# First full raw-Bass version of the fused pre-LN block: MQA causal attention with bf16-split scores plus the quantised ternary FFN, software-pipelined over 16 batches

A Trainium2 kernel in raw Bass, reviewed for correctness before it was run.

## The reference

~~~python
import numpy as np
import jax
import jax.numpy as jnp
def _softmax(x, axis=-1):
    return jax.nn.softmax(x, axis=axis)
def _gelu(x):
    return jax.nn.gelu(x, approximate=True)
def _silu(x):
    return jax.nn.silu(x)
def _sigmoid(x):
    return jax.nn.sigmoid(x)
def _layernorm(x, axis=-1, eps=1e-05):
    m = jnp.mean(x, axis=axis, keepdims=True)
    v = jnp.var(x, axis=axis, keepdims=True)
    return (x - m) / jnp.sqrt(v + eps)
def _scatter_add(tgt, idx, src, axis=0):
    return tgt.at[idx].add(src)
def _segment_sum(src, seg, n):
    return jax.ops.segment_sum(src, seg, n)
kernel_name = 'mk_seq_preln_d1_jaxref_r8_85ff47'
def setup_inputs(seed: int=0):
    np.random.seed(seed)
    _w = jnp.asarray
    def _L0_attn_setup():
        import jax, jax.numpy as jnp
        import numpy as np
        N_EMBD = 128
        N_HEAD = 16
        HEAD_DIM = N_EMBD // N_HEAD
        LATENT_DIM = N_EMBD // 2
        B, T = (4, 256)
        key = jax.random.key(seed)
        ks = jax.random.split(key, 5)
        def init(k, fan_in, fan_out):
            bound = 1.0 / np.sqrt(fan_in)
            return jax.random.uniform(k, (fan_in, fan_out), jnp.float32, -bound, bound)
        return {'x': jax.random.normal(ks[0], (B, T, N_EMBD), jnp.float32), 'Wc_down': init(ks[1], N_EMBD, LATENT_DIM), 'Wq_up': init(ks[2], LATENT_DIM, N_EMBD), 'Wkv_up': init(ks[3], LATENT_DIM, 2 * HEAD_DIM), 'Wc_proj': init(ks[4], N_EMBD, N_EMBD)}
    _L0_attn_in = _L0_attn_setup()
    def _L0_ffn_setup():
        import jax, jax.numpy as jnp
        import numpy as np
        B, S, D_IN, D_OUT = (16, 512, 128, 128)
        ACT_BITS = 8
        QB = float(2 ** (ACT_BITS - 1) - 1)
        key = jax.random.key(seed)
        k1, k2, k3 = jax.random.split(key, 3)
        x = jax.random.normal(k1, (B, S, D_IN), dtype=jnp.float32)
        ternary_weight = jax.random.randint(k2, (D_OUT, D_IN), 0, 3, dtype=jnp.int32)
        bias = jax.random.normal(k3, (D_OUT,), dtype=jnp.float32)
        act_scale = (jnp.max(jnp.abs(x)) / QB).astype(jnp.float32)
        return {'x': x, 'ternary_weight': ternary_weight, 'bias': bias, 'act_scale': act_scale}
    _L0_ffn_in = _L0_ffn_setup()
    _d = {'L0_attn_x': _L0_attn_in['x'], 'L0_attn_Wc_down': _L0_attn_in['Wc_down'], 'L0_attn_Wq_up': _L0_attn_in['Wq_up'], 'L0_attn_Wkv_up': _L0_attn_in['Wkv_up'], 'L0_attn_Wc_proj': _L0_attn_in['Wc_proj'], 'L0_ffn_ternary_weight': _L0_ffn_in['ternary_weight'], 'L0_ffn_bias': _L0_ffn_in['bias'], 'L0_ffn_act_scale': _L0_ffn_in['act_scale']}
    _x0 = _d['L0_attn_x']
    _d['L0_attn_x'] = jax.random.normal(jax.random.fold_in(jax.random.key(seed), 1), (16, 512, 128), dtype=_x0.dtype)
    del _x0
    return _d
def reference(L0_attn_x, L0_attn_Wc_down, L0_attn_Wq_up, L0_attn_Wkv_up, L0_attn_Wc_proj, L0_ffn_ternary_weight, L0_ffn_bias, L0_ffn_act_scale):
    def _L0_attn_ref(x, Wc_down, Wq_up, Wkv_up, Wc_proj):
        import jax, jax.numpy as jnp
        import numpy as np
        N_EMBD = 128
        N_HEAD = 16
        HEAD_DIM = N_EMBD // N_HEAD
        LATENT_DIM = N_EMBD // 2
        B, T = (4, 256)
        Bsz, Tlen, C = x.shape
        latent = x @ Wc_down
        q = (latent @ Wq_up).reshape(Bsz, Tlen, N_HEAD, HEAD_DIM)
        kv = latent @ Wkv_up
        k, v = (kv[..., :HEAD_DIM], kv[..., HEAD_DIM:])
        scale = 1.0 / np.sqrt(HEAD_DIM)
        att = jnp.einsum('bthd,bsd->bhts', q, k) * scale
        causal = jnp.tril(jnp.ones((Tlen, Tlen), dtype=bool))
        att = jnp.where(causal[None, None], att, -jnp.inf)
        att = jax.nn.softmax(att, axis=-1)
        y = jnp.einsum('bhts,bsd->bthd', att, v).reshape(Bsz, Tlen, C)
        return y @ Wc_proj
    def _L0_ffn_ref(x, ternary_weight, bias, act_scale):
        import jax, jax.numpy as jnp
        import numpy as np
        B, S, D_IN, D_OUT = (16, 512, 128, 128)
        ACT_BITS = 8
        QB = float(2 ** (ACT_BITS - 1) - 1)
        scale = jnp.maximum(act_scale, 1e-05)
        x_int = jnp.clip(jnp.round(x / scale), -QB, QB)
        x_dq = jnp.nan_to_num(x_int * scale, nan=0.0, posinf=10000.0, neginf=-10000.0)
        w = ternary_weight.astype(jnp.float32) - 1.0
        return jnp.einsum('bsi,oi->bso', x_dq, w) + bias
    x = L0_attn_x
    x = x + _L0_attn_ref(_layernorm(x, axis=-1), L0_attn_Wc_down, L0_attn_Wq_up, L0_attn_Wkv_up, L0_attn_Wc_proj)
    x = x + _L0_ffn_ref(_layernorm(x, axis=-1), L0_ffn_ternary_weight, L0_ffn_bias, L0_ffn_act_scale)
    return x
_drawn_inputs = setup_inputs
def setup_inputs(seed=0):
    import zlib
    import numpy as np
    out = dict(_drawn_inputs(seed))
    spreads = {}
    factors = {'L0_attn_Wq_up': 6.241}
    for name, (base, spread) in spreads.items():
        noise = np.random.default_rng([zlib.crc32(name.encode()), seed]).standard_normal(out[name].shape)
        drawn = base * np.exp(spread * noise) if base else spread * noise
        out[name] = jnp.asarray(drawn.astype(out[name].dtype))
    for name, factor in factors.items():
        out[name] = (out[name] * factor).astype(out[name].dtype)
    return out
~~~

## The kernel

A first version; none has passed the check yet.

The kernel runs both residual layers for 16 batches of 512 tokens as a four-stage pipeline: projections, row maxima, scores with exp and PV, then output projection with the FFN. Each turn works on four batches at once, with ring buffers of three. Queries and keys are split into three bf16 parts each, giving 72 contraction rows, so bf16 matmuls reproduce fp32 scores. Extra rows carry the causal mask for the maxima and the negated maximum for the scores. All ordering uses hand-counted semaphores, with turns 3 to 14 inside a hardware loop and the rest unrolled.

~~~python
from contextlib import ExitStack
import concourse.bass as bass
from concourse import mybir
F32 = mybir.dt.float32
BF16 = mybir.dt.bfloat16
I32 = mybir.dt.int32
ALU = mybir.AluOpType
ACT = mybir.ActivationFunctionType
AX_X = mybir.AxisListType.X
NB, T, C = 16, 512, 128
H, D = 16, 8
LATENT = 64
NT = T // 128
PARTS = 3
KQ = PARTS * PARTS * D
GRP = 16
R_MASK = KQ
K_MAX = 96
R_M = 96
K_S = R_M + PARTS
TQ = 8
NTILE = T // TQ
NEG = -1.0e38
SCALE = 1.0 / float(D) ** 0.5
EPS = 1e-5
QB = 127.0
ROUND = 12582912.0
BIGGEST = 3.0e38
RING = 3
HQ = 4
MASKS = 28
CHUNKS = 20
UNITS = 12
SLOTS = UNITS
STEPS = [(g, (2 * g, 2 * g + 1)) for g in range(16)] + [(i // 2, (i,)) for i in range(32, NTILE)]
NSTEP = len(STEPS)
def step_places():
    cost = [len(tiles) * GRP * (g + 1) + 100 for g, tiles in STEPS]
    total, at, out = sum(cost), 0, [[] for _ in range(4 * SLOTS)]
    for k, c in enumerate(cost):
        out[min(4 * SLOTS - 1, int((at + c / 2) * 4 * SLOTS / total))].append(k)
        at += c
    return out
PLACES = step_places()
def has_q(it): return 0 <= it < NB
def has_m(it): return 0 <= it - 1 < NB
def has_b(it): return 0 <= it - 2 < NB
def has_c(it): return 0 <= it - 3 < NB
LAST_TURN = NB + 3
STEADY = (3, NB - 1)
AUX = [("Qtr", has_q), ("Qq", has_q), ("Cproj", has_c), ("Qk", has_q), ("Qv", has_q),
       ("Ctr", has_c), ("Cffn", has_c), ("Msel", has_m)]
def aux_use(it, name):
    if isinstance(it, int):
        before = sum(on(e) for e in range(it) for _, on in AUX)
        for n, on in AUX:
            if n == name:
                return before
            before += on(it)
    start = sum(on(e) for e in range(STEADY[0]) for _, on in AUX)
    return (it - STEADY[0]) * len(AUX) + (start + [n for n, _ in AUX].index(name))
def wait(eng, sem, value):
    if not isinstance(value, int) or value > 0:
        eng.wait_ge(sem, value)
def program(nc, x, w_down, w_q, w_kv, w_proj, w_tern, bias, act_scale, out):
    with ExitStack() as ctx:
        def sb(name, shape, dt):
            return ctx.enter_context(nc.sbuf_tensor(name, shape, dt))
        def sem(name):
            return ctx.enter_context(nc.semaphore(name))
        score_ps = ctx.enter_context(nc.psum_tensor("score_ps", [128, 4, 512], F32))
        pv_ps = ctx.enter_context(nc.psum_tensor("pv_ps", [128, 512], F32))
        max_ps = ctx.enter_context(nc.psum_tensor("max_ps", [128, 2, 512], F32))
        aux_ps = ctx.enter_context(nc.psum_tensor("aux_ps", [128, 512], F32))
        ident = sb("ident", [128, 128], F32)
        ident_b = sb("ident_b", [128, 128], BF16)
        select = sb("select", [128, TQ, 32], BF16)
        half_neg = sb("half_neg", [128, NT], F32)
        part_row = sb("part_row", [1, 2, PARTS, PARTS, D], F32)
        part_col = sb("part_col", [KQ, 2], F32)
        wd_sb = sb("wd_sb", [128, LATENT], F32)
        wdT_sb = sb("wdT_sb", [LATENT, 128], F32)
        wq_sb = sb("wq_sb", [LATENT, C], F32)
        wkv_sb = sb("wkv_sb", [LATENT, 2 * D], F32)
        wdq = sb("wdq", [128, C], F32)
        wdk = sb("wdk", [128, PARTS * PARTS, D], F32)
        wdv = sb("wdv", [128, D], F32)
        wp_sb = sb("wp_sb", [128, C], F32)
        wt_i = sb("wt_i", [128, C], I32)
        wt_b = sb("wt_b", [128, C], BF16)
        wt_T = sb("wt_T", [128, C], BF16)
        bias_sb = sb("bias_sb", [128, C], F32)
        scale_sb = sb("scale_sb", [128, 4], F32)
        xa = sb("xa", [128, RING, NT, C], F32)
        st1 = sb("st1", [128, NT, 6], F32)
        mv1 = sb("mv1", [128, NT, 2], F32)
        ln1 = sb("ln1", [128, 4, NT], F32)
        xn = sb("xn", [128, NT, C], F32)
        xnT = sb("xnT", [128, T], F32)
        q1 = sb("q1", [128, T], BF16)
        q_r = sb("q_r", [128, T], F32)
        q2 = sb("q2", [128, T], BF16)
        q3 = sb("q3", [128, T], BF16)
        k1 = sb("k1", [KQ, T], BF16)
        k_r = sb("k_r", [KQ, T], F32)
        k2 = sb("k2", [KQ, T], BF16)
        kf = sb("kf", [KQ, T], BF16)
        q_rows = [sb(f"q_rows{n}", [128, H, TQ, NTILE], BF16) for n in range(RING)]
        k_rows = [sb(f"k_rows{n}", [128, T], BF16) for n in range(RING)]
        k_mask = [sb(f"k_mask{n}", [128, T], BF16) for n in range(RING)]
        v_ones = [sb(f"v_ones{n}", [128, NT, 32], F32) for n in range(RING)]
        neg_max = sb("neg_max", [128, NTILE], F32)
        m_r = sb("m_r", [128, 2, NTILE], F32)
        m_parts = sb("m_parts", [128, PARTS, NTILE], BF16)
        m_rows = sb("m_rows", [32 * PARTS, T], BF16)
        probs = [sb(f"probs{n}", [128, w], F32) for n, w in enumerate((2048, 2048, 1024))]
        y_raw = sb("y_raw", [128, 2, T], F32)
        y_num = sb("y_num", [128, T], F32)
        y_den = sb("y_den", [128, T], F32)
        y_inv = sb("y_inv", [128, T], F32)
        yT = sb("yT", [128, T], F32)
        xr = sb("xr", [128, NT, C], F32)
        x1 = sb("x1", [128, NT, C], F32)
        x1b = sb("x1b", [128, NT, C], F32)
        st2 = sb("st2", [128, NT, 6], F32)
        mv2 = sb("mv2", [128, NT, 2], F32)
        ln2 = sb("ln2", [128, 5, NT], F32)
        z = sb("z", [128, NT, C], F32)
        z_neg = sb("z_neg", [128, NT, C], F32)
        z_lo = sb("z_lo", [128, NT, C], F32)
        xq = sb("xq", [128, NT, C], BF16)
        xqT = sb("xqT", [128, T], BF16)
        o_sb = sb("o_sb", [128, NT, C], F32)
        w_loaded = sem("w_loaded")
        pool_set = sem("pool_set")
        dve_set = sem("dve_set")
        act_set = sem("act_set")
        pe_set = sem("pe_set")
        part_moved = sem("part_moved")
        x_loaded = sem("x_loaded")
        ln1_stats = sem("ln1_stats")
        ln1_aggr = sem("ln1_aggr")
        ln1_step = sem("ln1_step")
        xn_done = sem("xn_done")
        aux_filled = sem("aux_filled")
        aux_free = sem("aux_free")
        q1_done = sem("q1_done")
        q2_done = sem("q2_done")
        q3_done = sem("q3_done")
        k1_done = sem("k1_done")
        k2_done = sem("k2_done")
        kf_done = sem("kf_done")
        q_moved = sem("q_moved")
        k_moved = sem("k_moved")
        max_ready = sem("max_ready")
        max_done = sem("max_done")
        m_split = sem("m_split")
        m_moved = sem("m_moved")
        score_ready = sem("score_ready")
        exp_done = sem("exp_done")
        masked = sem("masked")
        pv_done = sem("pv_done")
        pv_copied = sem("pv_copied")
        y_moved = [sem(f"y_moved{n}") for n in range(2)]
        inv_done = sem("inv_done")
        y_ready = sem("y_ready")
        xr_loaded = sem("xr_loaded")
        ln2_stats = sem("ln2_stats")
        ln2_aggr = sem("ln2_aggr")
        ln2_step = sem("ln2_step")
        z_step = sem("z_step")
        xq_done = sem("xq_done")
        x1b_done = sem("x1b_done")
        o_stored = sem("o_stored")
        carried = sem("carried")
        N_WEIGHTS = 6 + HQ * 4
        POOL_SET = 10 + 7 * RING
        Y_MOVES = 16 * 2 * 4
        def tokens(dram):
            return dram.rearrange("(n p) c -> p n c", p=128)
        def halves(dram):
            v = dram.rearrange("(i n a) c -> a i n c", n=NT, a=2)
            return v[0], v[1]
        def apart(eng, value):
            if not isinstance(value, int):
                eng.sem_inc(carried, 1)
        def positions(a):
            return a[:, :].rearrange("p (a i) -> p a i", a=TQ)
        def by_position(a):
            return a[:, :].rearrange("p (i a) -> p a i", a=TQ)
        def run_turns(eng, turn):
            for it in range(STEADY[0]):
                turn(it, it % RING)
            with eng.Fori(0, (STEADY[1] - STEADY[0]) // RING) as i:
                for u in range(RING):
                    turn(i * RING + (STEADY[0] + u), (STEADY[0] + u) % RING)
            for it in range(STEADY[1], LAST_TURN):
                turn(it, it % RING)
        def on(it, stage):
            return stage(it) if isinstance(it, int) else True
        block = ctx.enter_context(nc.Block())
        @block.sync
        def _(sp):
            sp.dma_start(xa[:, 0], tokens(x[0])).then_inc(x_loaded, 16)
            sp.dma_start(wd_sb[:, :], w_down).then_inc(w_loaded, 16)
            sp.dma_start(wq_sb[:, :], w_q).then_inc(w_loaded, 16)
            sp.dma_start(wkv_sb[:, :], w_kv).then_inc(w_loaded, 16)
            sp.dma_start(wt_i[:, :], w_tern).then_inc(w_loaded, 16)
            sp.dma_start(bias_sb[:, :], bias.rearrange("(a c) -> a c", a=1).broadcast_to([128, C])).then_inc(w_loaded, 16)
            sp.dma_start(scale_sb[:, 0:1], act_scale.broadcast_to([128, 1])).then_inc(w_loaded, 16)
            for r in range(4):
                for hq in range(HQ):
                    head, row = 4 * hq + r, 32 * r + D * hq
                    sp.dma_start(wp_sb[row:row + D, :], w_proj[D * head:D * head + D, :]).then_inc(w_loaded, 16)
            sp.wait_ge(pool_set, POOL_SET)
            for n in range(2):
                sp.dma_start(part_col[:, n:n + 1], part_row[0:1, n].rearrange("a b c d -> a (b c d)")).then_inc(part_moved, 16)
            def move_y(b, hq):
                wait(sp, pv_copied, b * HQ + (hq + 1))
                if hq == 0:
                    wait(sp, y_ready, b)
                for r in range(4):
                    row = 32 * r + D * hq
                    sp.dma_start(y_num[row:row + D, :], y_raw[32 * r:32 * r + D, hq % 2]).then_inc(y_moved[hq % 2], 16)
                    sp.dma_start(y_den[row:row + D, :], y_raw[32 * r + D:32 * r + 2 * D, hq % 2]).then_inc(y_moved[hq % 2], 16)
            def turn(it, ring):
                if on(it, lambda e: e + 1 < NB):
                    wait(sp, xn_done, (it + 1) * NT)
                    sp.dma_start(xa[:, (ring + 1) % RING], tokens(x[it + 1])).then_inc(x_loaded, 16)
                if on(it, has_c):
                    wait(sp, aux_free, aux_use(it - 1, "Cproj") + 1 if not isinstance(it, int) or it > 3 else 0)
                    for n, half in enumerate(halves(x[it - 3])):
                        sp.dma_start(xr[64 * n:64 * n + 64], half).then_inc(xr_loaded, 16)
                if on(it, has_q):
                    wait(sp, score_ready, (it - 2) * CHUNKS)
                    wait(sp, q3_done, it + 1)
                    for a, part in enumerate((q1, q2, q3)):
                        for c in range(PARTS):
                            row = (a * PARTS + c) * D
                            sp.dma_start(q_rows[ring][row:row + D],
                                         part[:, :]).then_inc(q_moved, 16)
                if on(it, has_b):
                    move_y(it - 2, 0)
                if on(it, has_q):
                    wait(sp, max_ready, (it - 2) * NSTEP)
                    wait(sp, kf_done, it + 1)
                    sp.dma_start(k_rows[ring][0:KQ, :], kf[:, :]).then_inc(k_moved, 16)
                    sp.dma_start(k_mask[ring][0:KQ, :], kf[:, :]).then_inc(k_moved, 16)
                if on(it, has_b):
                    move_y(it - 2, 1)
                    move_y(it - 2, 2)
                if on(it, has_c):
                    wait(sp, aux_free, aux_use(it, "Cffn") + 1)
                    for n, half in enumerate(halves(out[it - 3])):
                        sp.dma_start(half, o_sb[64 * n:64 * n + 64]).then_inc(o_stored, 16)
                if on(it, has_m):
                    wait(sp, aux_free, aux_use(it, "Msel") + 1)
                    for n in range(PARTS):
                        sp.dma_start(q_rows[(ring - 1) % RING][R_M + n:R_M + n + 1],
                                     m_rows[32 * n:32 * n + H, :]).then_inc(m_moved, 16)
                if on(it, has_b):
                    move_y(it - 2, 3)
            run_turns(sp, turn)
            sp.wait_ge(o_stored, 32 * NB)
        @block.tensor
        def _(pe):
            pe.wait_ge(w_loaded, 16 * N_WEIGHTS)
            pe.wait_ge(pool_set, POOL_SET)
            pe.transpose(aux_ps[0:LATENT, 0:128], wd_sb[:, :], ident[:, :]).then_inc(pe_set, 1)
            pe.wait_ge(act_set, 1)
            pe.matmul(aux_ps[:, 0:C], wdT_sb[:, :], wq_sb[:, :].rearrange("l (h d) -> l d h", d=D),
                      start=True, stop=True)
            pe.matmul(aux_ps[:, C:C + 2 * D], wdT_sb[:, :], wkv_sb[:, :], start=True, stop=True).then_inc(pe_set, 1)
            pe.wait_ge(dve_set, RING + 3)
            pe.transpose(pv_ps[:, 0:64].bitcast(BF16), wt_b[:, :], ident_b[:, :]).then_inc(pe_set, 1)
            pe.wait_ge(act_set, 2 + PARTS * PARTS + 2)
            def aux_wait(it, name):
                wait(pe, aux_free, aux_use(it, name))
            def scores(b, ring, unit):
                hq, kind = divmod(unit, 3)
                kr = k_rows[ring]
                def queries(head, j):
                    return q_rows[ring][0:K_S, head, :, 16 * j:NTILE]
                chunk0 = 5 * hq + (0, 2, 4)[kind]
                for n in range(2 if kind < 2 else 1):
                    chunk = chunk0 + n
                    wait(pe, exp_done, b * CHUNKS + (chunk - 1))
                    if unit == 0 and n == 0:
                        wait(pe, m_moved, (b + 1) * 16 * PARTS)
                    half = 2 * (chunk % 2)
                    if kind == 2:
                        for r in range(4):
                            s = pe.matmul(score_ps[:, half + r // 2, 256 * (r % 2):256 * (r % 2) + 256],
                                          kr[0:K_S, 256:384], queries(4 * hq + r, 2), start=True, stop=True)
                    else:
                        for r in (2 * n, 2 * n + 1):
                            bank = score_ps[:, half + r % 2]
                            if kind == 0:
                                s = pe.matmul(bank, kr[0:K_S, 0:128], queries(4 * hq + r, 0), start=True, stop=True)
                            else:
                                bank = bank.rearrange("p (a i) -> p a i", a=TQ)
                                pe.matmul(bank[:, :, 0:48], kr[0:K_S, 128:256], queries(4 * hq + r, 1),
                                          start=True, stop=True)
                                s = pe.matmul(bank[:, :, 48:64], kr[0:K_S, 384:512], queries(4 * hq + r, 3),
                                              start=True, stop=True)
                    s.then_inc(score_ready, 1)
                    yield
            def products(b, ring, unit):
                hq, kind = divmod(unit, 3)
                wait(pe, masked, b * MASKS + (7 * hq + (2, 6, 7)[kind]))
                if kind == 0:
                    wait(pe, pv_copied, b * HQ + hq)
                v, p = v_ones[ring], probs[kind][:, :]
                pieces = {0: [(0, 0, 64)], 1: [(1, 0, 64), (3, 48, 64)], 2: [(2, 0, 32)]}[kind]
                for j, at, pitch in pieces:
                    heads = p.rearrange("p (r a i) -> p r a i", r=4, i=pitch)
                    for r in range(4):
                        rows = pv_ps[32 * r:32 * r + 32, :].rearrange("p (a i) -> p a i", a=TQ)
                        s = pe.matmul(rows[:, :, 16 * j:NTILE], v[:, j, :],
                                      heads[:, r, :, at:at + NTILE - 16 * j],
                                      start=(kind == 0), stop=(kind == 2), skip_group_check=True)
                s.then_inc(pv_done, 1)
            def maxima(b, ring, place):
                for k in PLACES[place]:
                    g, tiles = STEPS[k]
                    wait(pe, max_done, b * NSTEP + (k - 1))
                    if k == 0:
                        wait(pe, q_moved, (b + 1) * 16 * PARTS * PARTS)
                        wait(pe, k_moved, (b + 1) * 32)
                    width = GRP * (g + 1)
                    for n, i in enumerate(tiles):
                        q_tile = q_rows[ring][0:K_MAX].rearrange("p h a i -> p (h a i)")[:, i:H * T:NTILE]
                        at = n * width
                        if g:
                            pe.matmul(max_ps[:, k % 2, at:at + width - GRP], q_tile,
                                      k_rows[ring][0:K_MAX, 0:width - GRP], start=True, stop=True)
                        s = pe.matmul(max_ps[:, k % 2, at + width - GRP:at + width], q_tile,
                                      k_mask[ring][0:K_MAX, width - GRP:width], start=True, stop=True)
                    s.then_inc(max_ready, 1)
            def turn(it, ring):
                q, m, b, c = (on(it, s) for s in (has_q, has_m, has_b, has_c))
                rm, rb = (ring - 1) % RING, (ring - 2) % RING
                for slot in range(SLOTS):
                    steps = scores(it - 2, rb, slot) if b else iter(())
                    next(steps, None)
                    if m:
                        maxima(it - 1, rm, 4 * slot)
                    next(steps, None)
                    next(steps, None)
                    if m:
                        maxima(it - 1, rm, 4 * slot + 1)
                    if slot == 0 and q:
                        wait(pe, xn_done, (it + 1) * NT)
                        aux_wait(it, "Qtr")
                        for n in range(NT):
                            s = pe.transpose(aux_ps[:, 128 * n:128 * n + 128], xn[:, n, :], ident[:, :])
                        s.then_inc(aux_filled, 1)
                    if slot == 1 and q:
                        aux_wait(it, "Qq")
                        pe.matmul(aux_ps[:, :], wdq[:, :], xnT[:, :], start=True, stop=True).then_inc(aux_filled, 1)
                    if slot == 2 and c:
                        wait(pe, y_ready, it - 2)
                        aux_wait(it, "Cproj")
                        for n in range(NT):
                            s = pe.matmul(aux_ps[:, 128 * n:128 * n + 128], yT[:, 128 * n:128 * n + 128], wp_sb[:, :],
                                          start=True, stop=True)
                        s.then_inc(aux_filled, 1)
                    if slot == 3 and q:
                        aux_wait(it, "Qk")
                        pe.matmul(aux_ps[0:KQ, :], wdk[:, :, :].rearrange("c g d -> c (g d)"), xnT[:, :],
                                  start=True, stop=True).then_inc(aux_filled, 1)
                    if slot == 4 and q:
                        aux_wait(it, "Qv")
                        for n in range(NT):
                            s = pe.matmul(aux_ps[:, D * n:D * n + D], xnT[:, 128 * n:128 * n + 128], wdv[:, :],
                                          start=True, stop=True)
                        s.then_inc(aux_filled, 1)
                    if slot == 7 and c:
                        wait(pe, xq_done, it - 2)
                        aux_wait(it, "Ctr")
                        for n in range(NT):
                            s = pe.transpose(aux_ps[:, 64 * n:64 * n + 64].bitcast(BF16), xq[:, n, :], ident_b[:, :])
                        s.then_inc(aux_filled, 1)
                    if slot == 9 and c:
                        aux_wait(it, "Cffn")
                        for n in range(NT):
                            s = pe.matmul(aux_ps[:, 128 * n:128 * n + 128], xqT[:, 128 * n:128 * n + 128], wt_T[:, :],
                                          start=True, stop=True)
                        s.then_inc(aux_filled, 1)
                    if m:
                        maxima(it - 1, rm, 4 * slot + 2)
                    if b and slot:
                        products(it - 2, rb, slot - 1)
                    if m:
                        maxima(it - 1, rm, 4 * slot + 3)
                if m:
                    wait(pe, m_split, it * 5)
                    aux_wait(it, "Msel")
                    for tl in range(TQ):
                        for n in range(PARTS):
                            s = pe.matmul(aux_ps[32 * n:32 * n + 32, NTILE * tl:NTILE * tl + NTILE], select[:, tl, :], m_parts[:, n, :],
                                          start=True, stop=True)
                    s.then_inc(aux_filled, 1)
                if b:
                    products(it - 2, rb, UNITS - 1)
            run_turns(pe, turn)
        @block.scalar
        def _(act):
            act.wait_ge(pe_set, 1)
            act.copy(wdT_sb[:, :], aux_ps[0:LATENT, 0:128]).then_inc(act_set, 1)
            act.wait_ge(pe_set, 2)
            act.copy(wdq[:, :], aux_ps[:, 0:C]).then_inc(act_set, 1)
            for g in range(PARTS * PARTS):
                act.copy(wdk[:, g, :], aux_ps[:, C:C + D]).then_inc(act_set, 1)
            act.copy(wdv[:, :], aux_ps[:, C + D:C + 2 * D]).then_inc(act_set, 1)
            act.wait_ge(pe_set, 3)
            act.copy(wt_T[:, :], pv_ps[:, 0:64].bitcast(BF16)).then_inc(act_set, 1)
            act.wait_ge(part_moved, 32)
            def exps(b, unit):
                hq, kind = divmod(unit, 3)
                for n in range(2 if kind < 2 else 1):
                    chunk = 5 * hq + (0, 2, 4)[kind] + n
                    wait(act, score_ready, b * CHUNKS + (chunk + 1))
                    if n == 0:
                        wait(act, pv_done, b * UNITS + (unit - 2))
                    half = 2 * (chunk % 2)
                    act.activation(probs[kind][:, 1024 * n:1024 * n + 1024],
                                   score_ps[:, half:half + 2].rearrange("p a b -> p (a b)"),
                                   ACT.Exp, scale=SCALE).then_inc(exp_done, 1)
            def copy_products(b, hq):
                wait(act, pv_done, b * UNITS + 3 * (hq + 1))
                wait(act, y_moved[hq % 2], (b * (HQ // 2) + hq // 2) * Y_MOVES)
                act.copy(y_raw[:, hq % 2], pv_ps[:, :]).then_inc(pv_copied, 1)
            def turn(it, ring):
                q, m, b, c = (on(it, s) for s in (has_q, has_m, has_b, has_c))
                for slot in range(SLOTS):
                    if b:
                        exps(it - 2, slot)
                    if slot == 0 and q:
                        wait(act, aux_filled, aux_use(it, "Qtr") + 1)
                        act.copy(xnT[:, :], aux_ps[:, :]).then_inc(aux_free, 1)
                    if slot == 1 and q:
                        wait(act, aux_filled, aux_use(it, "Qq") + 1)
                        wait(act, q_moved, it * 16 * PARTS * PARTS)
                        act.copy(positions(q1), by_position(aux_ps)).then_inc(q1_done, 1)
                    if slot == 3 and q:
                        wait(act, aux_filled, aux_use(it, "Qk") + 1)
                        act.activation(k1[:, :], aux_ps[0:KQ, :], ACT.Copy, scale=part_col[:, 0:1]).then_inc(k1_done, 1)
                    if slot == 7 and c:
                        wait(act, aux_filled, aux_use(it, "Ctr") + 1)
                        act.copy(xqT[:, :], aux_ps[:, 0:256].bitcast(BF16)).then_inc(aux_free, 1)
                    if b and slot % 3 == 0 and slot:
                        copy_products(it - 2, slot // 3 - 1)
                if m:
                    wait(act, aux_filled, aux_use(it, "Msel") + 1)
                    wait(act, m_moved, (it - 1) * 16 * PARTS)
                    act.copy(m_rows[:, :], aux_ps[0:32 * PARTS, :]).then_inc(aux_free, 1)
                if b:
                    copy_products(it - 2, HQ - 1)
            run_turns(act, turn)
        @block.vector
        def _(dve):
            for n in range(RING):
                dve.memset(v_ones[n][:, :, :], 1.0).then_inc(dve_set, 1)
            dve.wait_ge(dve_set, RING)
            dve.wait_ge(w_loaded, 16 * N_WEIGHTS)
            dve.tensor_scalar(scale_sb[:, 1:2], scale_sb[:, 0:1], EPS, None, ALU.max).then_inc(dve_set, 1)
            dve.wait_ge(dve_set, RING + 1)
            dve.reciprocal(scale_sb[:, 2:3], scale_sb[:, 1:2]).then_inc(dve_set, 1)
            dve.tensor_scalar(wt_b[:, :], wt_i[:, :], -1.0, None, ALU.add).then_inc(dve_set, 1)
            dve.tensor_scalar(scale_sb[:, 3:4], scale_sb[:, 1:2], BIGGEST, None, ALU.min).then_inc(dve_set, 1)
            dve.wait_ge(dve_set, RING + 4)
            def moments(src, st, mv, b, stats, aggr):
                for n in range(NT):
                    dve.bn_stats(st[:, n, :], src[:, n, :]).then_inc(stats, 1)
                wait(dve, stats, (b + 1) * NT)
                apart(dve, b)
                for n in range(NT):
                    dve.bn_aggr(mv[:, n, :], st[:, n, :]).then_inc(aggr, 1)
            def moments1(b, ring):
                wait(dve, x_loaded, (b + 1) * 16)
                wait(dve, xn_done, b * NT)
                moments(xa[:, ring], st1, mv1, b, ln1_stats, ln1_aggr)
            def maxima(b, place):
                for k in PLACES[place]:
                    g, tiles = STEPS[k]
                    wait(dve, max_ready, b * NSTEP + (k + 1))
                    if k == 0:
                        wait(dve, m_split, b * 5)
                    n = len(tiles)
                    width = GRP * (g + 1)
                    src = max_ps[:, k % 2, 0:n * width].rearrange("p (n w) -> p n w", n=n)
                    dve.tensor_reduce(neg_max[:, tiles[0]:tiles[0] + n], src, AX_X, ALU.max,
                                      negate=True).then_inc(max_done, 1)
            def turn(it, ring):
                q, m, b, c = (on(it, s) for s in (has_q, has_m, has_b, has_c))
                for slot in range(SLOTS):
                    if slot == 0 and c:
                        for n in range(2):
                            wait(dve, y_moved[n], (it - 2) * (HQ // 2) * Y_MOVES)
                        wait(dve, y_ready, it - 3)
                        dve.reciprocal(y_inv[:, :], y_den[:, :]).then_inc(inv_done, 1)
                    if m:
                        for n in range(4):
                            maxima(it - 1, 4 * slot + n)
                    if slot == 1 and q:
                        wait(dve, q1_done, it + 1)
                        wait(dve, q3_done, it)
                        dve.tensor_tensor(positions(q_r), by_position(aux_ps), positions(q1), ALU.subtract).then_inc(aux_free, 1)
                    if slot == 2 and c:
                        wait(dve, aux_filled, aux_use(it, "Cproj") + 1)
                        wait(dve, xr_loaded, (it - 2) * 32)
                        wait(dve, x1b_done, it - 3)
                        wait(dve, z_step, (it - 3) * (NT + 5))
                        dve.tensor_tensor(x1[:, :, :], aux_ps[:, :].rearrange("p (n c) -> p n c", n=NT), xr[:, :, :],
                                          ALU.add).then_inc(aux_free, 1)
                        wait(dve, aux_free, aux_use(it, "Cproj") + 1)
                        moments(x1, st2, mv2, it - 3, ln2_stats, ln2_aggr)
                    if slot == 3 and q:
                        wait(dve, k1_done, it + 1)
                        wait(dve, kf_done, it)
                        dve.tensor_tensor(k_r[:, :], aux_ps[0:KQ, :], k1[:, :], ALU.subtract).then_inc(aux_free, 1)
                    if slot == 4 and q:
                        wait(dve, aux_filled, aux_use(it, "Qv") + 1)
                        wait(dve, pv_done, (it - 2) * UNITS)
                        dve.tensor_copy(v_ones[ring][:, :, 0:D],
                                        aux_ps[:, 0:NT * D].rearrange("p (n d) -> p n d", n=NT)).then_inc(aux_free, 1)
                    if slot == 5 and on(it, lambda e: e + 1 < NB):
                        moments1(it + 1, (ring + 1) % RING)
                    if slot == 9 and c:
                        wait(dve, aux_filled, aux_use(it, "Cffn") + 1)
                        wait(dve, x1b_done, it - 2)
                        wait(dve, o_stored, (it - 3) * 32)
                        dve.scalar_tensor_tensor(out=o_sb[:, :, :].rearrange("p n c -> p (n c)"), in0=aux_ps[:, :],
                                                 scalar=scale_sb[:, 3:4],
                                                 in1=x1b[:, :, :].rearrange("p n c -> p (n c)"),
                                                 op0=ALU.mult, op1=ALU.add).then_inc(aux_free, 1)
                if m:
                    wait(dve, max_done, it * NSTEP)
                    if not isinstance(it, int) or it > 1:
                        wait(dve, aux_filled, aux_use(it - 1, "Msel") + 1)
                    dve.tensor_copy(m_parts[:, 0, :], neg_max[:, :]).then_inc(m_split, 1)
                    wait(dve, m_split, it * 5 - 4)
                    dve.tensor_tensor(m_r[:, 0, :], neg_max[:, :], m_parts[:, 0, :], ALU.subtract).then_inc(m_split, 1)
                    wait(dve, m_split, it * 5 - 3)
                    dve.tensor_copy(m_parts[:, 1, :], m_r[:, 0, :]).then_inc(m_split, 1)
                    wait(dve, m_split, it * 5 - 2)
                    dve.tensor_tensor(m_r[:, 1, :], m_r[:, 0, :], m_parts[:, 1, :], ALU.subtract).then_inc(m_split, 1)
                    wait(dve, m_split, it * 5 - 1)
                    dve.tensor_copy(m_parts[:, 2, :], m_r[:, 1, :]).then_inc(m_split, 1)
            moments1(0, 0)
            run_turns(dve, turn)
        @block.gpsimd
        def _(pool):
            count = [0]
            def done(ins):
                ins.then_inc(pool_set, 1)
                count[0] += 1
                pool.wait_ge(pool_set, count[0])
            done(pool.memset(ident[:, :], 0.0))
            done(pool.memset(ident_b[:, :], 0.0))
            done(pool.memset(select[:, :, :], 0.0))
            done(pool.memset(part_row[:, :, :, :, :], 0.0))
            done(pool.memset(half_neg[:, :], -0.5))
            done(pool.affine_select(out=ident[:, :], in_=ident[:, :], compare_op=ALU.not_equal, fill=1.0, base=0,
                                    pattern=[[-1, 128]], channel_multiplier=1))
            done(pool.affine_select(out=ident_b[:, :], in_=ident_b[:, :], compare_op=ALU.not_equal, fill=1.0, base=0,
                                    pattern=[[-1, 128]], channel_multiplier=1))
            done(pool.affine_select(out=select[:, :, :], in_=select[:, :, :], compare_op=ALU.not_equal, fill=1.0,
                                    base=0, pattern=[[-1, TQ], [-TQ, 32]], channel_multiplier=1))
            done(pool.memset(part_row[:, 0, :, 1:3, :], 1.0))
            done(pool.memset(part_row[:, 1, :, 2:3, :], 1.0))
            for n in range(RING):
                done(pool.memset(q_rows[n][64:128, :, :], 0.0))
                one_hot = q_rows[n][64:96].rearrange("p h a (g b) -> p h a g b", b=GRP // TQ)
                for h in range(H):
                    last = pool.affine_select(out=one_hot[:, h], in_=one_hot[:, h], compare_op=ALU.not_equal,
                                              fill=1.0, base=R_MASK - 64,
                                              pattern=[[1, TQ], [0, T // GRP], [TQ, GRP // TQ]],
                                              channel_multiplier=-1)
                done(last)
                done(pool.memset(k_rows[n][64:96, :], 0.0))
                done(pool.memset(k_rows[n][96:128, :], 1.0))
                done(pool.memset(k_mask[n][64:96, :], 0.0))
                done(pool.memset(k_mask[n][96:128, :], 0.0))
                done(pool.affine_select(out=k_mask[n][64:96, :].rearrange("p (g t) -> p g t", t=GRP),
                                        in_=k_mask[n][64:96, :].rearrange("p (g t) -> p g t", t=GRP),
                                        compare_op=ALU.is_ge, fill=NEG, base=-(R_MASK - 64),
                                        pattern=[[0, T // GRP], [-1, GRP]], channel_multiplier=1))
            assert count[0] == POOL_SET
            def small_ln(mv, ln, step, b, per, aggr):
                wait(pool, aggr, (b + 1) * NT)
                apart(pool, b)
                pool.tensor_scalar(ln[:, 0, :], mv[:, :, 1], EPS, 1.0, ALU.add, ALU.mult).then_inc(step, 1)
                pool.tensor_scalar(ln[:, 1, :], mv[:, :, 0], -1.0, 0.0, ALU.mult, ALU.add).then_inc(step, 1)
                wait(pool, step, b * per + 2)
                pool.tensor_tensor(ln[:, 2, :], ln[:, 0, :], half_neg[:, :], ALU.pow).then_inc(step, 1)
                wait(pool, step, b * per + 3)
                apart(pool, b)
            def norm1(b, ring):
                small_ln(mv1, ln1, ln1_step, b, 4, ln1_aggr)
                pool.tensor_tensor(ln1[:, 3, :], ln1[:, 1, :], ln1[:, 2, :], ALU.mult).then_inc(ln1_step, 1)
                wait(pool, ln1_step, (b + 1) * 4)
                apart(pool, b)
                for n in range(NT):
                    pool.tensor_scalar(xn[:, n, :], xa[:, ring, n, :], ln1[:, 2, n:n + 1], ln1[:, 3, n:n + 1],
                                       ALU.mult, ALU.add).then_inc(xn_done, 1)
            def select_causal(b, unit):
                hq, kind = divmod(unit, 3)
                for n in range(2 if kind < 2 else 1):
                    chunk = 5 * hq + (0, 2, 4)[kind] + n
                    wait(pool, exp_done, b * CHUNKS + (chunk + 1))
                    apart(pool, b)
                    p = probs[kind][:, 1024 * n:1024 * n + 1024]
                    tiles = p.rearrange("p (ra i) -> p ra i", i=32 if kind == 2 else 64)
                    for at in {0: [0], 1: [0, 48], 2: [0]}[kind]:
                        v = tiles[:, :, at:at + 16]
                        pool.affine_select(out=v, in_=v, compare_op=ALU.is_ge, fill=0.0, base=0,
                                           pattern=[[0, 4 if kind == 2 else 2], [1, TQ], [TQ, 16]],
                                           channel_multiplier=-1).then_inc(masked, 1)
            def quantise(b):
                small_ln(mv2, ln2, ln2_step, b, 5, ln2_aggr)
                pool.tensor_scalar(ln2[:, 4, :], ln2[:, 2, :], scale_sb[:, 2:3], 0.0, ALU.mult, ALU.add).then_inc(ln2_step, 1)
                wait(pool, ln2_step, b * 5 + 4)
                pool.tensor_tensor(ln2[:, 3, :], ln2[:, 1, :], ln2[:, 4, :], ALU.mult).then_inc(ln2_step, 1)
                wait(pool, ln2_step, (b + 1) * 5)
                apart(pool, b)
                zs = b * (NT + 5)
                for n in range(NT):
                    pool.tensor_scalar(z[:, n, :], x1[:, n, :], ln2[:, 4, n:n + 1], ln2[:, 3, n:n + 1],
                                       ALU.mult, ALU.add).then_inc(z_step, 1)
                wait(pool, z_step, zs + NT)
                apart(pool, b)
                pool.tensor_scalar(z_neg[:, :, :], z[:, :, :], -1.0, 0.0, ALU.mult, ALU.add).then_inc(z_step, 1)
                pool.tensor_scalar(z_lo[:, :, :], z[:, :, :], QB, -QB, ALU.min, ALU.max).then_inc(z_step, 1)
                wait(pool, z_step, zs + NT + 2)
                apart(pool, b)
                pool.tensor_scalar(z[:, :, :], z_neg[:, :, :], QB, -QB, ALU.min, ALU.max).then_inc(z_step, 1)
                wait(pool, z_step, zs + NT + 3)
                pool.tensor_tensor(z_neg[:, :, :], z_lo[:, :, :], z[:, :, :], ALU.subtract).then_inc(z_step, 1)
                wait(pool, z_step, zs + NT + 4)
                apart(pool, b)
                pool.tensor_scalar(z_lo[:, :, :], z_neg[:, :, :], 0.5, ROUND, ALU.mult, ALU.add).then_inc(z_step, 1)
                wait(pool, z_step, zs + NT + 5)
                apart(pool, b)
                pool.tensor_scalar(xq[:, :, :], z_lo[:, :, :], -ROUND, 1.0, ALU.add, ALU.mult).then_inc(xq_done, 1)
            pool.wait_ge(w_loaded, 16 * N_WEIGHTS)
            pool.wait_ge(part_moved, 32)
            pool.wait_ge(dve_set, RING + 4)
            norm1(0, 0)
            def turn(it, ring):
                q, m, b, c = (on(it, s) for s in (has_q, has_m, has_b, has_c))
                for slot in range(SLOTS):
                    if b:
                        select_causal(it - 2, slot)
                    if slot == 0 and c:
                        wait(pool, inv_done, it - 2)
                        if not isinstance(it, int) or it > 3:
                            wait(pool, aux_filled, aux_use(it - 1, "Cproj") + 1)
                        for n in range(2):
                            wait(pool, y_moved[n], (it - 2) * (HQ // 2) * Y_MOVES)
                        pool.tensor_tensor(yT[:, :], y_num[:, :], y_inv[:, :], ALU.mult).then_inc(y_ready, 1)
                    if slot == 1 and q:
                        wait(pool, aux_free, aux_use(it, "Qq") + 1)
                        wait(pool, q_moved, it * 16 * PARTS * PARTS)
                        apart(pool, it)
                        pool.tensor_scalar(q2[:, :], q_r[:, :], 1.0, 0.0, ALU.mult, ALU.add).then_inc(q2_done, 1)
                        wait(pool, q2_done, it + 1)
                        pool.tensor_tensor(q3[:, :], q_r[:, :], q2[:, :], ALU.subtract).then_inc(q3_done, 1)
                    if slot == 3 and q:
                        wait(pool, aux_free, aux_use(it, "Qk") + 1)
                        wait(pool, k_moved, it * 32)
                        apart(pool, it)
                        pool.tensor_scalar(k2[:, :], k_r[:, :], part_col[:, 1:2], 0.0, ALU.mult, ALU.add).then_inc(k2_done, 1)
                        wait(pool, k2_done, it + 1)
                        pool.tensor_tensor(kf[:, :], k_r[:, :], k2[:, :], ALU.subtract).then_inc(kf_done, 1)
                    if slot == 4 and c:
                        quantise(it - 3)
                        if not isinstance(it, int) or it > 3:
                            wait(pool, aux_free, aux_use(it - 1, "Cffn") + 1)
                        pool.tensor_tensor(x1b[:, :, :], x1[:, :, :],
                                           bias_sb[:, :].rearrange("p (a c) -> p a c", a=1).broadcast_to([128, NT, C]),
                                           ALU.add).then_inc(x1b_done, 1)
                    if slot == 6 and on(it, lambda e: e + 1 < NB):
                        wait(pool, aux_filled, aux_use(it, "Qtr") + 1)
                        norm1(it + 1, (ring + 1) % RING)
            run_turns(pool, turn)
_INS = ["L0_attn_x", "L0_attn_Wc_down", "L0_attn_Wq_up", "L0_attn_Wkv_up", "L0_attn_Wc_proj",
        "L0_ffn_ternary_weight", "L0_ffn_bias", "L0_ffn_act_scale"]
def kernel(**inputs):
    import numpy as _np
    import concourse.bacc as _bacc
    from concourse import mybir as _mybir
    from concourse.bass_utils import run_bass_kernel_spmd as _run
    nc = _bacc.Bacc("TRN2", target_bir_lowering=False, num_devices=1)
    arrays, args = {}, []
    for name in _INS:
        a = _np.ascontiguousarray(inputs[name])
        if name == "L0_ffn_act_scale":
            a = a.reshape(1, 1)
        arrays[f"in_{name}_dram"] = a
        args.append(nc.dram_tensor(f"in_{name}_dram", a.shape, _mybir.dt.from_np(a.dtype), kind="ExternalInput").ap())
    args.append(nc.dram_tensor("out_dram", (NB, T, C), _mybir.dt.float32, kind="ExternalOutput").ap())
    program(nc, *args)
    r = _run(nc, [arrays], core_ids=[0])
    return r.results[0]["out_dram"]
~~~

## The check

The check is the build for the chip, then a run in the instruction-level simulator with its race detector on. The run must end, and the outputs must be finite and agree with the reference within bounds. The ways it can end:

A. it passes
B. a data race: two accesses to the same memory (SBUF, PSUM or DRAM) that nothing orders, a PSUM bank conflict among them
C. a semaphore race: a wait that different increments can meet, or an increment or clear that is not ordered with a wait and can change what the wait sees
D. deadlock or hang: instructions wait on each other for ever, whether the build finds the cycle, the simulator stops, or the run times out
E. NaN or inf turns up in an output or on the way
F. wrong values: finite, but they differ from the reference by more than the check allows
G. a read of memory that was never written or still holds another tile's data, or an access out of bounds
H. the build refuses the kernel: no space, an operand or instruction that the hardware rules do not allow, or a check of the builder such as low-precision accumulation
I. the chip stops the program with an error

## The review, before the run

**aux_ps, one bank, eight uses a turn.** PE issues Qtr, Qq, Cproj, Qk, Qv, Ctr, Cffn, Msel, the order of `AUX`. Each use increments `aux_filled` once and `aux_free` once. Turns 0, 1 and 2 have 4, 5 and 5 uses, so `start` is 14 and the loop adds 8 per turn. ACT and DVE both increment `aux_free`, but each fill waits for every earlier free, so no count is ambiguous. In Qq and Qk, DVE reads only after `q1_done` or `k1_done`. In the loop at it=3, `aux_use(it - 1, "Cproj") + 1` gives 9, which turn 1 already reached.

**Other PSUM.** The tensors take 4+1+2+1 = 8 banks.
- Scores: chunk c waits for `chunk - 1` exps, so the same half is free. 20 chunks is even, so parity holds across batches.
- Maxima: 48 steps, also even. The widest step is 2·256 or 512 columns, within a bank.
- PV: kind 0 starts each 32-partition quadrant over all 512 columns. Kinds 1 and 2 add into subsets. The Trainium skill's PSUM page makes the cleared region bank × quadrant, so the four open groups do not disturb each other. `pv_copied` guards the restart.

**Counts.**
- `POOL_SET` is 10+21 = 31, matching the `done` calls.
- `w_loaded` counts 22 DMAs.
- `act_set` is 1+1+9+1+1 = 13.
- `masked` is 2+4+1 = 7 per head group.
- `z_step` is 4+5 and `ln2_step` is 5.
- `y_moved` is 128 per move, alternating between two semaphores.

**DMA semaphores.** A later round is never in flight before the earlier one is known complete. ACT waits `q_moved` before rewriting q1, Pool waits `k_moved` before kf, and ACT waits `m_moved` before m_rows.

**Ring reuse.** q_rows and k_rows for batch `it` wait on `score_ready, (it - 2) * CHUNKS`, which covers batch it-3. k_mask adds `max_ready`. v_ones waits on `pv_done`. xa waits on `xn_done`. probs waits for unit-3 through `pv_done ... (unit - 2)`. For z_lo and xq, reuse is ordered through DVE's `ln2_aggr`.

**Deadlock.** Each turn was followed slot by slot.
- DVE finishes four places before its aux work, and PE issues the aux matmul before the third of those places.
- The `copy_products` at slot 3 needs products(2) in PE slot 3, whose mask comes from Pool slot 2.
- SP's `move_y(…, 0)` needs `y_ready` from Pool slot 0.
- No cycle appears, and turns 15 to 18 also close.

**Layout.**
- q partitions are d·16+h, matching the flat order into `[8,16,8,64]`.
- Position a·64+i stands for token 8i+a, and `halves` uses the same map for xr and out.
- The one-hot row is 72+(a+8b), and the mask fills where r < t.
- `select` maps row h·8+tl to head h.
- wp_sb rows 32r+8hq match head 4hq+r.
- The k parts give hi, mid and lo for c = 0, 1, 2.

**Uninitialised reads.** q_rows 64..127 and k_rows 64..127 are set first, so contraction rows 0..98 are all written. y_den receives all 128 rows.

**Numerics.** Future keys are exponentiated before masking. Scaled scores have a spread near 0.7, so exp stays far from overflow. Rounding flips change an output by about 0.04 against a spread near 9.

**SBUF.** The tensors total well under 208 KiB per partition.

**Least trust.** Builder acceptance is the weakest area.
- DMAs pair unequal shapes: `q_rows[ring][row:row + D]` is [8,16,8,64] against [128,512], and `part_col` is [72,1] against [1,72]. Element counts and order agree, and each side's partitions are in dim 0.
- `select_causal` gives a three-dimension pattern for a two-dimension free view. Its element counts agree.
- `ALU.pow` runs in a Pool tensor_tensor.
- `apart` separates register waits from some instructions but not from `scalar_tensor_tensor`.
- Only the last of 16 one-hot selects increments `pool_set`. This relies on in-order completion, as the PE groups do.

None of these is contradicted by anything visible.

Chances: A 0.55, B 0.10, C 0.04, D 0.05, E 0.02, F 0.07, G 0.02, H 0.14, I 0.01.

Forecast: A.

## The result

The version passed the check.

## Why

The version passed. That shows the build accepted it, the simulated run ended, the race detector stayed quiet and the outputs matched. No variant with a line removed is shown, so every broken variant below is not run. The reasons come from reading the code.

**The shared bank `aux_ps`.** Up to eight unrelated results a turn pass through this one bank. `aux_wait(it, name)` makes each PE fill wait until every earlier use has been freed, so `aux_filled` and `aux_free` have one meaning at every value. Turns 0, 1 and 2 use it 4, 5 and 5 times, so `aux_use` starts the loop at 14 and adds 8 a turn. The loop covers turns 3 to 14 in four trips of three, and turn 15 takes the integer path at 14 + 12·8 = 110. An entry out of order in `AUX` would give the uses it displaces wrong counts, which could give a stall or an early access.

**Two readers of one fill.** For Qq and Qk, ACT copies the high part and DVE subtracts it. ACT increments `q1_done` or `k1_done`, and only DVE increments `aux_free`. DVE's `wait(dve, q1_done, it + 1)` therefore keeps the two engines off the bank at the same time. An `aux_free` increment on ACT's copy as well would count the use twice and let PE overwrite the bank early.

**PV accumulation.** The four heads of one `hq` share one bank but own one 32-partition quadrant each. `start=(kind == 0)` covers all 512 columns of the quadrant; kinds 1 and 2 add to column subsets. `wait(pe, pv_copied, b * HQ + hq)` stands before each restart. Two heads placed in one quadrant would share its written-bits and would no longer be independent.

**Ping-pong parity.** Scores use `chunk % 2` with 20 chunks a batch, and maxima use `k % 2` with 48 steps. Both counts are even, so the waits on `chunk - 1` and `k - 1` stay right across a batch boundary. With an odd count, two consecutive uses at the boundary would fall on the same buffer while the wait still allowed one outstanding use.

**DMA counts.** Completions of one semaphore from two rounds never mix. q1 waits for all of `q_moved` from earlier rounds before it is rewritten. `y_moved` is split in two, and `copy_products` waits for the full earlier total on its half. `o_sb` waits on `o_stored, (it - 3) * 32` before its next write. With partial totals, later transfers could fill in for earlier ones.

**Rows 64 to 98.** Pool sets rows 64 to 127 of `q_rows` and `k_rows`. SP waits on `POOL_SET` before any loop DMA, and the `q3_done` and `kf_done` that the row DMAs wait on come from Pool after its setup, so the loaded rows 64 to 71 overwrite the fill and not the reverse. The `POOL_SET` wait itself is needed for the `part_row` moves, which follow it directly.

**Numbers.** Three bf16 parts on each side give nine products in 72 rows. Subtracting the row maximum cancels in the softmax, so its own rounding does not matter. Future keys pass through exp before `affine_select` clears them. With a scaled spread near 0.7 that stays finite.

**Not settled.** The margin to the bounds is not shown. The purpose of `apart` is not shown either: it increments `carried`, which nothing waits on. The DMAs that pair unequal shapes and the Pool `ALU.pow` are known to be accepted and to give right values here, and nothing more is shown.

## On a chip

The pass leaves open whether DMAs that pair [8,16,8,64] with [128,512], and the Pool `ALU.pow`, behave on the chip as in the simulator; nothing shown settles this. The Trainium skill's page "GPSIMD Engine Reference" says consecutive Pool instructions do not synchronise the eight cores with each other. By the code, dependent Pool steps wait on semaphores, and the elementwise ones read only their own partitions.

## The review in hindsight

The forecast was right. The steps that carried it were these: `aux_use` followed through the 4, 5 and 5 uses of the first turns to the value 9 at turn 3, the even counts of 20 chunks and 48 steps, and the slot-by-slot walk for cycles. Together these covered the shared bank, the two-way buffers and the search for cycles. The harder claim, that `z_lo` and `xq` reuse is ordered through `ln2_aggr`, also holds. That count follows the DVE read of Cproj, whose fill had to wait for the earlier Ctr use to be freed.

One real gap is in the sentence "A later round is never in flight before the earlier one is known complete." It is stated for all DMA semaphores but supported only for `q_moved`, `k_moved` and `m_moved`. `y_moved`, `x_loaded`, `xr_loaded` and `o_stored` were not named there. They hold through ACT's `y_moved` wait in `copy_products`, through `xn_done`, through `aux_free` of the previous Cproj, and through DVE's own `o_stored` wait.

The builder-acceptance doubts got 0.14 and did not come true. They could not be closed from the code, so leaving weight there was fair.

## What to carry to other kernels

When one PSUM bank serves many uses under a shared pair of semaphores, compute the running count for the peeled turns, the first loop trip and the first turn after the loop, and check that each use is released exactly once, by its last reader. For a buffer picked by a counter modulo two that restarts on each outer trip, check that the count per outer trip is even. For every DMA semaphore that a loop waits for round by round, not only for the total of all its transfers, find the wait that proves the earlier round complete before the next round is issued, because an intermediate value does not say which bytes have landed.
